# A change to a kernel

A Trainium2 kernel in raw Bass. Each change is traced through the code before it is run; then its result is given, and at the end why.

## The inputs

The reference program's inputs, by name, type and shape:

~~~text
x: float32 [32, 128, 128]
ctx_1024: float32 [32, 77, 128]
mask_BxS2_bk0: bool [32, 77]
L0_attn_w_qkv: float32 [384, 128]
L0_attn_w_out: float32 [128, 128]
L0_xattn_Wk: float32 [128, 128]
L0_xattn_Wv: float32 [128, 128]
L0_xattn_bv: float32 [128]
L0_xattn_Wq: float32 [128, 128]
L0_xattn_bq: float32 [128]
L0_xattn_Wo: float32 [128, 128]
L0_xattn_bo: float32 [128]
L0_ffn_router_kernel_DE: float32 [128, 8]
L0_ffn_kernel_gating_EDF: float32 [8, 128, 256]
L0_ffn_kernel_up_EDF: float32 [8, 128, 256]
L0_ffn_kernel_down_EFD: float32 [8, 256, 128]
L1_attn_P_q: float32 [16, 128, 64]
L1_attn_P_k: float32 [16, 128, 64]
L1_attn_P_v: float32 [16, 128, 64]
L1_attn_P_o: float32 [16, 128, 64]
L1_xattn_Wq: float32 [128, 128]
L1_xattn_bq: float32 [128]
L1_xattn_Wk: float32 [128, 128]
L1_xattn_bk: float32 [128]
L1_xattn_Wv: float32 [128, 128]
L1_xattn_bv: float32 [128]
L1_xattn_Wo: float32 [128, 128]
L1_xattn_bo: float32 [128]
L1_ffn_gate_w: float32 [128, 8]
L1_ffn_w1: float32 [8, 128, 512]
L1_ffn_b1: float32 [8, 512]
L1_ffn_w2: float32 [8, 512, 128]
L1_ffn_b2: float32 [8, 128]
L1_ffn_gamma: float32 [128]
L1_ffn_beta: float32 [128]
L2_attn_ln_g: float32 [128]
L2_attn_ln_b: float32 [128]
L2_attn_in_proj_w: float32 [512, 128]
L2_attn_conv_w: float32 [256, 1, 4]
L2_attn_conv_b: float32 [256]
L2_attn_x_proj_w: float32 [96, 256]
L2_attn_dt_proj_w: float32 [256, 64]
L2_attn_dt_proj_b: float32 [256]
L2_attn_A_log: float32 [256, 16]
L2_attn_D: float32 [256]
L2_attn_out_proj_w: float32 [128, 256]
L2_attn_dim_reduce_w: float32 [128, 256]
L2_attn_dim_reduce_b: float32 [128]
L2_attn_glu_w: float32 [256, 128]
L2_attn_glu_b: float32 [256]
L2_xattn_wq: float32 [128, 128]
L2_xattn_bq: float32 [128]
L2_xattn_wk: float32 [128, 128]
L2_xattn_bk: float32 [128]
L2_xattn_wv: float32 [128, 128]
L2_xattn_bv: float32 [128]
L2_xattn_wo: float32 [128, 128]
L2_xattn_bo: float32 [128]
L2_ffn_gate_w: float32 [128, 8]
L2_ffn_w0: float32 [128, 128]
L2_ffn_b0: float32 [128]
L2_ffn_w1: float32 [128, 128]
L2_ffn_b1: float32 [128]
L3_attn_Wq: float32 [128, 128]
L3_attn_bq: float32 [128]
L3_attn_Wk: float32 [128, 128]
L3_attn_bk: float32 [128]
L3_attn_Wv: float32 [128, 128]
L3_attn_bv: float32 [128]
L3_attn_Wo: float32 [128, 128]
L3_attn_bo: float32 [128]
L3_xattn_Wq: float32 [128, 128]
L3_xattn_Wkv: float32 [256, 128]
L3_xattn_Wout: float32 [128, 128]
L3_xattn_bout: float32 [128]
L3_ffn_w1: float32 [512, 128]
L3_ffn_conv_w: float32 [512, 1, 3]
L3_ffn_conv_b: float32 [512]
L3_ffn_w2: float32 [128, 512]
~~~

## The kernel

This version passes the check below. Parts that the changes do not touch are left out, as marked.

~~~python
from contextlib import ExitStack
import numpy as np
import concourse.bass as bass
from concourse import mybir
ALU = mybir.AluOpType
ACT = mybir.ActivationFunctionType
AX = mybir.AxisListType
F32 = mybir.dt.float32
BF16 = mybir.dt.bfloat16
U32 = mybir.dt.uint32
U8 = mybir.dt.uint8
B, T, D, C = 32, 128, 128, 77
# ... lines 13 to 15 left out
N = NB * T
# ... lines 17 to 19 left out
E = 8
# ... lines 21 to 43 left out
def rows_below(w):
    out = np.zeros((128, w.shape[1]), w.dtype)
# ... lines 46 to 48 left out
    half = DH // 2
# ... lines 50 to 54 left out
def maximum_picker():
    out = np.zeros((128, H), np.float32)
# ... lines 57 to 137 left out
SIGNALS = dict(
# ... lines 139 to 145 left out
    proj="PE: a projection is in PSUM", proj_a="ACT has taken a projection", proj_d="DVE has taken a projection",
    proj_p="Pool has finished a projection",
# ... lines 148 to 167 left out
def declare(nc, ins, out, cols, rows, ctx):
    m = SharedNames()
    m.ins, m.out, m.cols, m.rows = ins, out, cols, rows
# ... lines 171 to 185 left out
    m.xT = [sb(f"xT{s}", [128, N]) for s in range(STREAMS)]
# ... lines 187 to 198 left out
    def dram(name, n):
        return [nc.dram_tensor(f"{name}{s}", (ROWS, H, n), BF16, kind="Internal").ap() for s in range(STREAMS)]
    m.dq, m.dk, m.dkc = dram("query_parts", N), dram("key_parts", N), dram("context_key_parts", NC_)
    m.bank = [[ctx.enter_context(nc.psum_tensor(f"bank{s}{k}", [128, 512], F32)) for k in range(4)]
              for s in range(STREAMS)]
# ... lines 204 to 225 left out
class Attention:
    def __init__(self, m, key):
        self.key, self.m = key, m
        self.ctx = key.endswith("x")
        self.Tk = C if self.ctx else T
        self.wide = key == "L1a"
        self.single = key == "L0x"
        self.blocks = 4 if self.wide else 1
        self.pairs = 2 if self.wide else 1
        self.dh = DH1 if self.wide else D
        self.nh = 4 if self.wide else 1
        self.scale = float(self.dh) ** -0.5
        self.col = m.cols[key][1]
        self.units = 4 if self.wide else 2
# ... lines 240 to 242 left out
        self.early = [t for t, x in enumerate(self.tiles(0)) if self.ctx and x[0][0] in "kv"]
        tiles = self.tiles(0)
        self.main = [t for t in range(len(tiles)) if t not in self.early]
        self.before = 0.5 * len(self.main) + 1.2
    def time(self, tick):
        whole = self.before + self.period * self.blocks + 1
        return 0.05 + 0.945 * (tick + self.before) / whole
    def first_tick(self, t):
        return -self.before + 0.5 * self.main.index(t)
    def unit(self, tick, delay):
        block, k = divmod(tick - delay, self.period)
        return (block, k) if 0 <= block < self.blocks and k < self.units else None
    def next_tiles(self, tick):
        block, j = divmod(tick + 4, self.period)
        return (block, range(2 * j, 2 * j + 2)) if 1 <= block < self.blocks and j < 3 else (block, ())
    def finished(self, tick, delay=0):
        block, k = divmod(tick - delay + 1, self.period)
        return block - 1 if k == 0 and 1 <= block <= self.blocks else None
    def bank(self, t):
        if t in self.early:
            return (0, 1, 3)[self.early.index(t) % 3]
        return t % 2 if self.wide else (0, 1, 3, 2)[t % 4]
    def w(self, name, lo=0, hi=None):
        at, width = self.col[name]
        return self.m.W[self.key][:, at + lo:at + (width if hi is None else hi)]
    def q(self, s):
# ... lines 269 to 276 stand in the diff
        return v[:, :, 2 * int(kind[1]):2 * int(kind[1]) + 2, :] if self.wide else v
    def p(self, s, u):
        return cut(self.m.big[s], 4736 + 512 * (u % 3), self.items, self.Tk)
    def pT(self, s, u):
        return cut(self.m.big[s], 6272 + 512 * (u % 2), self.items, T)[0:self.Tk]
    def on(self, s):
        return cut(self.m.big[s], 1024 if self.wide else 7296, NB, self.nh, self.dh)
    def on_pair(self, s, pair):
        on = self.on(s)
        if self.wide:
            on = on[:, :, 2 * pair:2 * pair + 2, :]
        return on
    def cT(self, s, pair):
        return cut(self.m.big[s], 6272 + 512 * pair, N)
    def turn_tmp(self, s, k):
        return cut(self.m.big[s], 4736 + 512 * k, NB, T)
    def tiles(self, block):
        out = []
        if self.wide:
            for name, dst in (("q", self.q), ("k", self.k), ("v", None)):
                for pair in range(2):
                    lo = 128 * (2 * block + pair)
                    kind = "T" if dst else f"V{pair}"
                    out.append((name, kind, self.w(name, lo, lo + 128), None, (dst, pair)))
            return out
        for n, dst in (("q", self.q), ("k", self.k)):
            bias = self.w(n + "b") if n + "b" in self.col else None
            out.append((n, "C" if n == "k" else "T", self.w(n), bias, (dst, 0)))
        out.append(("v", "V", self.w("v"), None, None))
        return out
    def taker(self, t, kind):
        if t in self.early:
            return "proj_a"
        return "proj_a" if t % 2 == 0 else "proj_d"
    def last_taken(self, block):
        last = {}
        tiles = self.tiles(block)
        for t in self.early + [t for t in range(len(tiles)) if t not in self.early]:
            last[self.taker(t, tiles[t][1])] = t
        return last
# ... lines 317 to 325 stand in the diff
        return self.m.bank[s][3][:, 0:self.items * (self.dh + 1)].rearrange("p (a c) -> p a c", c=self.dh + 1)
    def on_slice(self, s, u):
        on = self.on(s)
        return on[:, :, u, :] if self.wide else on[:, 2 * u:2 * u + 2, 0, :]
def bias_picker(m, row, n):
    return m.sel3[0:96, row:row + 1].to_broadcast([96, n])
def attention_project_pe(pe, g, m, A, free, block, t):
    s = g.s
    name, kind, w, _bias, _dst = A.tiles(block)[t]
    k = A.bank(t)
    bank = m.bank[s][k]
    g.wait_free(pe, free, s, k)
    src = m.ctxT[s] if kind[0] == "C" or (kind[0] == "V" and A.ctx) else m.xT[s]
    if kind[0] == "V":
        brow = m.rows.get(A.key + "v")
        for b in range(NB):
            if brow is not None:
                pe.matmul(bank[0:A.Tk, 128 * b:128 * b + 128], bias_picker(m, brow, A.Tk), m.brow3[0:96, :],
                          start=True, stop=False)
            last = pe.matmul(bank[0:A.Tk, 128 * b:128 * b + 128],
                             src[:, b * A.Tk:(b + 1) * A.Tk], w, start=brow is None, stop=True)
    else:
        n = NC_ if kind[0] == "C" else N
        last = pe.matmul(bank[:, 0:n], w, src[:, 0:n], start=True, stop=True)
    last.then_inc(*g.one("proj", (A.key, block, t)))
    free[s, k] = (A.taker(t, kind), (A.key, block, t))
# ... lines 352 to 357 left out
def attention_pe(pe, g, m, A, free):
    s, ident = g.s, m.const["ident"]
    def turn_results(block):
        for pair in range(A.pairs):
            pe.wait_ge(*g.at("norm", (A.key, block, A.units - 1, "n")))
            g.wait_free(pe, free, s, 2 + pair)
            for b in range(NB):
                last = pe.transpose(m.bank[s][2 + pair][:, b * T:(b + 1) * T], A.on_pair(s, pair)[:, b, :], ident)
            last.then_inc(*g.one("ctx_tr", (A.key, block, pair)))
            free[s, 2 + pair] = ("ctx_a", (A.key, block, pair))
    def output(block):
        pe.wait_ge(*g.at("ctx_a", (A.key, block, A.pairs - 1)))
        if A.pairs == 1:
            g.wait_free(pe, free, s, 3)
        brow = m.rows.get(A.key + "o")
        for b in range(NB):
            dst = m.bank[s][3][:, b * D:(b + 1) * D]
            if brow is not None:
                pe.matmul(dst, bias_picker(m, brow, T), m.brow3[0:96, :], start=True, stop=False)
            for pair in range(A.pairs):
                at = 128 * (A.pairs * block + pair)
                last = pe.matmul(dst, A.cT(s, pair)[:, b * T:(b + 1) * T], A.w("o", at, at + 128),
                                 start=brow is None and pair == 0, stop=pair == A.pairs - 1)
        last.then_inc(*g.one("out", (A.key, block)))
        free[s, 3] = ("x_upd", (A.key, block))
    def scores(block, k):
# ... lines 384 to 389 stand in the diff
            q, kk, b, h = A.item(s, block, k, n)
            dst = m.bank[s][k % 2][:, n * A.Tk:(n + 1) * A.Tk]
            if A.wide:
                pe.matmul(dst, m.identb[:, :], m.causalb[:, :], start=True, stop=False)
            last = pe.matmul(dst, q, kk, start=not A.wide, stop=True)
        last.then_inc(*g.one("scores", (A.key, block, k)))
        free[s, k % 2] = ("shift", (A.key, block, k, "e"))
    def turn(block, u):
        pe.wait_ge(*g.at("prob", (A.key, block, u)))
        g.wait_free(pe, free, s, 2)
        for n in range(A.items):
            last = pe.transpose(m.bank[s][2][0:A.Tk, n * T:(n + 1) * T], A.p(s, u)[:, n, :], ident)
        last.then_inc(*g.one("turn", (A.key, block, u)))
        free[s, 2] = ("turned", (A.key, block, u))
    def values(block, u):
        pe.wait_ge(*g.at("turned", (A.key, block, u)))
        if u == 0 and block == 0:
            pe.wait_ge(*g.at("proj_p", (A.key, "ones")))
        g.wait_free(pe, free, s, 3)
# ... lines 409 to 418 left out
    for tick in range(-1, A.period * A.blocks + 1):
        block, tiles = A.next_tiles(tick)
        for t in tiles:
            yield A.time(tick + 0.5 * (t % 2))
            attention_project_pe(pe, g, m, A, free, block, t)
        if A.finished(tick) is not None:
            yield A.time(tick)
            turn_results(A.finished(tick))
        if A.finished(tick, 1) is not None:
            yield A.time(tick)
            output(A.finished(tick, 1))
        if A.unit(tick, 1):
            yield A.time(tick + 0.4)
            turn(*A.unit(tick, 1))
        if A.unit(tick, -1):
            yield A.time(tick + 0.4)
            scores(*A.unit(tick, -1))
        if A.unit(tick, A.lag - 1):
            yield A.time(tick + 0.8)
# ... lines 438 to 444 stand in the diff
    bank = m.bank[s][A.bank(t)]
# ... lines 446 to 451 stand in the diff
           .then_inc(*g.one("proj_a", (A.key, block, t)))
    else:
        n = NC_ if kind[0] == "C" else N
        act.activation(dst[0](s)[:, dst[1], :], bank[:, 0:n], ACT.Identity, bias=bias)\
           .then_inc(*g.one("proj_a", (A.key, block, t)))
def attention_early_act(act, g, m, A):
    yield 0.0
    if A.early:
        act.wait_ge(*g.at(*g.before))
    for t in A.early:
        attention_project_act(act, g, m, A, 0, t)
def attention_act(act, g, m, A):
    s = g.s
    def project(block, t):
        if A.taker(t, A.tiles(block)[t][1]) == "proj_a":
            attention_project_act(act, g, m, A, block, t)
    def exponentials(block, k):
        act.wait_ge(*g.at("shift", (A.key, block, k, "e")))
        act.activation(A.p(s, k), A.p(s, k), ACT.Exp, scale=A.scale)\
           .then_inc(*g.one("prob", (A.key, block, k)))
    def take_turned(block, u):
# ... lines 473 to 475 left out
        elif block >= 1:
            act.wait_ge(*g.at("out", (A.key, block - 1)))
        act.activation(A.pT(s, u).rearrange("p a b -> p (a b)"), m.bank[s][2][0:A.Tk, 0:A.items * T], ACT.Copy)\
           .then_inc(*g.one("turned", (A.key, block, u)))
    def take_results(block):
        for pair in range(A.pairs):
            act.wait_ge(*g.at("ctx_tr", (A.key, block, pair)))
            act.activation(A.cT(s, pair), m.bank[s][2 + pair][:, :], ACT.Copy)\
               .then_inc(*g.one("ctx_a", (A.key, block, pair)))
# ... lines 485 to 487 left out
    for tick in range(-2, A.period * A.blocks + 1):
# ... lines 489 to 491 left out
        block, tiles = A.next_tiles(tick)
        for t in tiles:
            yield A.time(tick + 0.5 + 0.5 * (t % 2))
            project(block, t)
        if A.unit(tick, 0):
            yield A.time(tick + 0.6)
            exponentials(*A.unit(tick, 0))
        if A.unit(tick, 1):
            yield A.time(tick + 0.9)
            take_turned(*A.unit(tick, 1))
def attention_dve(dve, g, m, A):
    s = g.s
    def project(block, t):
        name, kind, _w, bias, dst = A.tiles(block)[t]
        me = (A.key, block, t)
        bank = m.bank[s][A.bank(t)]
        dve.wait_ge(*g.at("proj", me))
        if block >= 1:
            dve.wait_ge(*g.at("pv" if kind[0] == "V" else "scores", (A.key, block - 1, A.units - 1)))
# ... lines 511 to 516 stand in the diff
            if bias is None:
                dve.tensor_copy(o, bank[:, 0:n]).then_inc(*g.one("proj_d", me))
            else:
                dve.tensor_scalar(o, bank[:, 0:n], bias, None, ALU.add).then_inc(*g.one("proj_d", me))
    def scores(k):
        return m.bank[s][k % 2][:, 0:A.items * A.Tk].rearrange("p (a c) -> p a c", c=A.Tk)
    def shift(block, k):
        me = (A.key, block, k)
        top = m.small[s][:, 4 * (k % 3):4 * (k % 3) + A.items]
        p, wide = A.p(s, k), [128, A.items, A.Tk]
        dve.wait_ge(*g.at("scores", me))
        if k >= 3:
            dve.wait_ge(*g.at("turn", (A.key, block, k - 3)))
        dve.tensor_reduce(top, scores(k), AX.X, ALU.max).then_inc(*g.one("shift", me + ("m",)))
        yield A.time(A.period * block + k + 0.4)
        dve.wait_ge(*g.at("shift", me + ("m",)))
        dve.tensor_tensor(p, scores(k), top[:, :, None].to_broadcast(wide), ALU.subtract)\
           .then_inc(*g.one("shift", me + ("e",)))
    def norm(block, u):
        me = (A.key, block, u)
        rec = m.small[s][:, 16 + 16 * (u % 2):16 + 16 * (u % 2) + A.items]
        dve.wait_ge(*g.at("pv", me))
        dve.reciprocal(rec, A.o(s)[:, :, A.dh]).then_inc(*g.one("norm", me + ("r",)))
        dve.wait_ge(*g.at("norm", me + ("r",)))
        if A.wide and block >= 1 and u == 0:
            dve.wait_ge(*g.at("ctx_tr", (A.key, block - 1, A.pairs - 1)))
        dve.tensor_tensor(A.on_slice(s, u), A.o(s)[:, :, 0:A.dh],
                          rec[:, :, None].to_broadcast([128, A.items, A.dh]), ALU.mult)\
           .then_inc(*g.one("norm", me + ("n",)))
    def add(block):
        dve.wait_ge(*g.at("out", (A.key, block)))
        if block >= 1:
            dve.wait_ge(*g.at("x_upd", (A.key, block - 1)))
# ... lines 550 to 555 stand in the diff
            project(0, t)
    for tick in range(-2, A.period * A.blocks + 1):
        if A.unit(tick, 0):
            yield A.time(tick)
            yield from shift(*A.unit(tick, 0))
        if A.unit(tick, A.lag):
            yield A.time(tick + 0.2)
            norm(*A.unit(tick, A.lag))
        if A.finished(tick, 1) is not None:
            yield A.time(tick + 0.5)
            add(A.finished(tick, 1))
        block, tiles = A.next_tiles(tick)
        for t in tiles:
            if A.taker(t, A.tiles(block)[t][1]) == "proj_d":
                yield A.time(tick + 0.5 + 0.5 * (t % 2))
                project(block, t)
def attention_pool(pool, g, m, A):
    s = g.s
    yield 0.04
    pool.memset(A.v(s)[:, :, :, A.dh:A.dh + 1].rearrange("p b h d -> p (b h) d"), 1.0)\
        .then_inc(*g.one("proj_p", (A.key, "ones")))
class Heads:
    def __init__(self, m, key):
        self.key, self.m = key, m
        self.ctx = key.endswith("x")
        self.Tk = C if self.ctx else T
        self.n = NB * self.Tk
        self.linear = key == "L0a"
        self.rotated = key == "L3a"
        self.masked = key == "L1x"
        self.rows = ROWS if self.masked else 72
        self.scale = float(DH) ** -0.5
        self.col = m.cols[key][1]
        self.units = 4 * H // 4
        self.x_lag = 0 if self.linear else 6
        self.pv_lag = self.x_lag + 2
        self.before = 7.0 if self.ctx else 10.0 if self.rotated else 9.0
        self.last = self.units + self.pv_lag + 2
        self.early = ["k", "v"] if self.ctx else []
        self.main = ["q"] if self.ctx else ["q", "qs", "k", "ks", "v"] if self.rotated else ["q", "k", "v"]
        self.bank = {}
        for i, name in enumerate(self.early):
            self.bank[name] = (0, 1)[i]
# ... lines 599 to 606 left out
    def time(self, tick):
        return 0.05 + 0.945 * (tick + self.before) / (self.before + self.last + 2.0)
    def split_at(self, i):
        return -self.before + (1.4 if self.linear or self.rotated else 0.4) + 1.0 * i
# ... lines 611 to 629 left out
        at, width = self.col[name]
        return self.m.W[self.key][:, at:at + width]
    def bias(self, name):
        return self.w(name + "b") if name + "b" in self.col else None
    def q(self, s):
        return cut(self.m.big[s], 0, 4096).bitcast(BF16).rearrange("p (h n) -> p h n", n=N)
    def k(self, s):
        return cut(self.m.big[s], 4096, H * self.n // 2).bitcast(BF16).rearrange("p (h n) -> p h n", n=self.n)
# ... lines 638 to 645 left out
    def cT(self, s):
        return cut(self.m.big[s], 8768, N)
    def parts(self, s, name):
        n = N if name == "q" else self.n
        at = 8768 if name == "q" else 9536
        return cut(self.m.big[s], at, 768).bitcast(BF16)[:, 0:3 * n].rearrange("p (i n) -> p i n", n=n)
    def whole(self, s, name, k=0):
        return cut(self.m.big[s], (0 if name == "q" else 4096) + 512 * k, N if name == "q" else self.n)
# ... lines 654 to 667 left out
def heads_project_pe(pe, g, m, A, free, name):
    s = g.s
    k = A.bank[name]
    bank = m.bank[s][k]
    src = m.ctxT[s] if A.ctx and name != "q" else m.xT[s]
    g.wait_free(pe, free, s, k)
    if name == "v":
        brow = m.rows.get(A.key + "v")
# ... lines 676 to 680 left out
        free[s, k] = ("proj_a", (A.key, "v"))
    else:
        n = A.n if name[0] == "k" else N
        last = pe.matmul(bank[:, 0:n], A.w(name), src[:, 0:n], start=True, stop=True)
        free[s, k] = ("proj_d", (A.key, name, "turned" if A.rotated else "phi" if A.linear else "rest"))
# ... lines 686 to 692 left out
def heads_pe(pe, g, m, A, free):
    s, ident = g.s, m.const["ident"]
    def columns(u):
        b = u % 4
        return [(4 * (u // 4) + n, slice(b * T, b * T + T), slice(b * A.Tk, b * A.Tk + A.Tk)) for n in range(4)]
# ... lines 698 to 701 left out
    def scores(u):
        stacks(u)
        g.wait_free(pe, free, s, A.bank["scores", u])
        bank = A.psum(s, ("scores", u))
        for n, (h, cq, ck) in enumerate(columns(u)):
            last = pe.matmul(bank[:, n * A.Tk:(n + 1) * A.Tk], A.q(s)[0:A.rows, h, cq], A.k(s)[0:A.rows, h, ck],
# ... lines 708 to 716 left out
    def shifted(u):
        if A.linear:
            stacks(u)
        elif u % 4 == 0:
            pe.wait_ge(*g.at("top_a", (A.key, u // 4)))
        g.wait_free(pe, free, s, A.bank["shifted", u])
        bank = A.psum(s, ("shifted", u))
        for n, (h, cq, ck) in enumerate(columns(u)):
            dst = bank[0:A.Tk, n * T:(n + 1) * T]
            last = pe.matmul(dst, A.k(s)[0:A.rows, h, ck], A.q(s)[0:A.rows, h, cq], start=True, stop=A.linear)
# ... lines 727 to 732 left out
    def values(u):
        pe.wait_ge(*g.at("prob_d" if A.linear else "prob", (A.key, u)))
        if u == 0:
            pe.wait_ge(*g.at("proj_a", (A.key, "v")))
            pe.wait_ge(*g.at("proj_p", (A.key, "ones")))
        if u % 4 == 0:
            g.wait_free(pe, free, s, 3)
        bank = m.bank[s][3]
# ... lines 741 to 765 left out
    def output():
        pe.wait_ge(*g.at("ctx_a", (A.key, 0, 0)))
        g.wait_free(pe, free, s, 3)
        brow = m.rows.get(A.key + "o")
# ... lines 770 to 776 left out
    for i, name in enumerate(A.main):
        yield A.time(-A.before + 0.5 * i)
# ... lines 779 to 781 left out
    for tick in range(0, A.last + 1):
        for what, u in A.steps(tick):
# ... lines 784 to 786 left out
            elif what == "top":
                yield A.time(tick + 0.1)
                maxima(u)
            elif what == "shifted":
                yield A.time(tick + 0.4)
                shifted(u)
            elif what == "pv":
                yield A.time(tick + 0.7)
                values(u)
            elif what == "back":
# ... lines 797 to 803 left out
def heads_values_act(act, g, m, A):
    s = g.s
    act.wait_ge(*g.at("proj", (A.key, "v")))
    bank = m.bank[s][A.bank["v"]]
    act.activation(A.v(s)[:, :, :, 0:DH], bank[0:A.Tk, :].rearrange("p (b h d) -> p b h d", b=NB, d=DH), ACT.Copy)\
       .then_inc(*g.one("proj_a", (A.key, "v")))
def heads_high_act(act, g, m, A, name):
    s = g.s
    parts = A.parts(s, name)
    if A.linear or A.rotated:
        if A.linear:
            act.wait_ge(*g.at("proj_d", (A.key, name, "phi")))
        else:
            act.wait_ge(*g.at("proj_p", (A.key, name)))
        ins = act.activation(parts[:, 0, :], A.whole(s, name), ACT.Copy)
    else:
        act.wait_ge(*g.at("proj", (A.key, name)))
        src = m.bank[s][A.bank[name]][:, 0:parts.shape[2]]
        if A.bias(name) is None:
            ins = act.activation(parts[:, 0, :], src, ACT.Copy)
        else:
            ins = act.activation(parts[:, 0, :], src, ACT.Identity, bias=A.bias(name))
    ins.then_inc(*g.one("proj_a", (A.key, name, "high")))
def heads_mid_act(act, g, m, A, name):
    s = g.s
    act.wait_ge(*g.at("proj_d", (A.key, name, "rest")))
    act.activation(A.parts(s, name)[:, 1, :], A.whole(s, name), ACT.Copy)\
       .then_inc(*g.one("proj_a", (A.key, name, "mid")))
def heads_early_act(act, g, m, A):
    yield 0.0
    if A.early:
        act.wait_ge(*g.at(*g.before))
# ... lines 836 to 839 left out
def heads_act(act, g, m, A):
    s = g.s
    def exponential(name):
        act.wait_ge(*g.at("proj", (A.key, name)))
        act.activation(A.whole(s, name), m.bank[s][A.bank[name]][:, 0:N], ACT.Exp)\
           .then_inc(*g.one("proj_a", (A.key, name, "exp")))
    def take_maxima(group):
# ... lines 847 to 849 left out
        act.activation(m.topT[s][0:ROWS, group % 2, :], A.psum(s, ("top", group))[:, :].bitcast(BF16)[0:ROWS, 0:T],
                       ACT.Copy).then_inc(*g.one("top_a", (A.key, group)))
# ... lines 852 to 857 left out
    def take_heads(group):
# ... lines 859 to 861 left out
        act.activation(A.oT(s).rearrange("p b t -> p (b t)"), m.bank[s][3][:, :], ACT.Copy)\
           .then_inc(*g.one("heads", (A.key, group)))
    def take_results():
        act.wait_ge(*g.at("ctx_tr", (A.key, 0, 0)))
        act.activation(A.cT(s), A.psum(s, ("results", 0))[:, :], ACT.Copy)\
           .then_inc(*g.one("ctx_a", (A.key, 0, 0)))
    names = [name for name in A.main if name in "qk"]
    for i, name in enumerate(names):
        if A.linear:
            yield A.time(-A.before + 0.5 * i + 0.3)
# ... lines 872 to 877 left out
    if "v" in A.main:
        yield A.time(-A.before + 4.0)
        heads_values_act(act, g, m, A)
    for tick in range(0, A.last + 1):
        for what, u in A.steps(tick):
# ... lines 883 to 885 left out
            elif what == "shifted" and not A.linear:
                yield A.time(tick + 0.7)
                probabilities(u)
            elif what == "pv" and u % 4 == 3:
                yield A.time(tick + 1.0)
                take_heads(u // 4)
            elif what == "results":
# ... lines 893 to 899 left out
def heads_rest_dve(dve, g, m, A, name):
    s = g.s
    parts = A.parts(s, name)
    dve.wait_ge(*g.at("proj_a", (A.key, name, "high")))
    if A.linear or A.rotated:
        ins = dve.tensor_tensor(A.whole(s, name), A.whole(s, name), parts[:, 0, :], ALU.subtract)
    else:
        src = m.bank[s][A.bank[name]][:, 0:parts.shape[2]]
        if A.bias(name) is None:
            ins = dve.tensor_tensor(A.whole(s, name), src, parts[:, 0, :], ALU.subtract)
        else:
            ins = dve.scalar_tensor_tensor(out=A.whole(s, name), in0=src, scalar=A.bias(name), in1=parts[:, 0, :],
                                           op0=ALU.add, op1=ALU.subtract)
    ins.then_inc(*g.one("proj_d", (A.key, name, "rest")))
def heads_low_dve(dve, g, m, A, name):
    s = g.s
    parts = A.parts(s, name)
    dve.wait_ge(*g.at("proj_a", (A.key, name, "mid")))
    dve.tensor_tensor(parts[:, 2, :], A.whole(s, name), parts[:, 1, :], ALU.subtract)\
       .then_inc(*g.one("proj_d", (A.key, name, "low")))
# ... lines 920 to 928 left out
def heads_dve(dve, g, m, A, base):
    s = g.s
    def phi(name):
        o, me = A.whole(s, name), (A.key, name)
        dve.wait_ge(*g.at("proj_a", me + ("exp",)))
        dve.tensor_scalar(o, o, 1.0, None, ALU.min).then_inc(*g.one("proj_d", me + ("min",)))
        dve.wait_ge(*g.at("proj_d", me + ("min",)))
        dve.scalar_tensor_tensor(out=o, in0=m.bank[s][A.bank[name]][:, 0:N], scalar=0.0, in1=o,
                                 op0=ALU.max, op1=ALU.add).then_inc(*g.one("proj_d", me + ("phi",)))
    def turned(name):
        n, k, table = name[0], len(name), A.w("cos" if len(name) == 1 else "sin")
        dve.wait_ge(*g.at("proj", (A.key, name)))
        dve.scalar_tensor_tensor(
            out=A.whole(s, n, k).rearrange("p (b t) -> p b t", t=T),
            in0=m.bank[s][A.bank[name]][:, :].rearrange("p (b t) -> p b t", t=T),
            scalar=A.bias(name), in1=table[:, None, :].to_broadcast([128, NB, T]),
            op0=ALU.add, op1=ALU.mult).then_inc(*g.one("proj_d", (A.key, name, "turned")))
# ... lines 946 to 960 left out
    def norm(group):
        me = (A.key, group)
        o, rec = A.o(s, group), A.rec(s, group)
        dve.wait_ge(*g.at("back", (A.key, group)))
        if A.linear:
            dve.tensor_scalar(rec, o[:, :, DH], 1e-6, None, ALU.max).then_inc(*g.one("norm", me + ("c",)))
            dve.wait_ge(*g.at("norm", me + ("c",)))
            dve.reciprocal(rec, rec).then_inc(*g.one("norm", me + ("r",)))
        else:
            dve.reciprocal(rec, o[:, :, DH]).then_inc(*g.one("norm", me + ("r",)))
        dve.wait_ge(*g.at("norm", me + ("r",)))
        dve.tensor_tensor(A.on(s)[:, :, 4 * group:4 * group + 4, :],
                          o[:, :, 0:DH].rearrange("p (b h) d -> p b h d", h=4),
                          rec.rearrange("p (b h) -> p b h", h=4)[:, :, :, None].to_broadcast([128, NB, 4, DH]),
                          ALU.mult).then_inc(*g.one("norm", me + ("n",)))
# ... lines 976 to 985 left out
    for i, name in enumerate(names):
        if A.linear:
            yield A.time(-A.before + 0.5 * i + 0.6)
            phi(name)
        if A.rotated:
            yield A.time(-A.before + 0.8 * i + 0.3)
            turned(name)
            yield A.time(-A.before + 0.8 * i + 0.6)
# ... lines 994 to 999 left out
    for tick in range(0, A.last + 1):
        for what, u in A.steps(tick):
# ... lines 1002 to 1004 left out
            elif what == "shifted" and A.linear:
                yield A.time(tick + 0.7)
                causal_products(u)
            elif what == "back":
# ... lines 1009 to 1012 left out
def heads_pool(pool, g, m, A):
    s = g.s
    yield 0.04
    pool.memset(A.v(s)[:, :, :, DH:DH + 1].rearrange("p b h d -> p (b h) d"), 1.0)\
        .then_inc(*g.one("proj_p", (A.key, "ones")))
    if A.rotated:
        for i, name in enumerate("qk"):
            yield A.time(-A.before + 0.8 * i + 0.9)
            pool.wait_ge(*g.at("proj_d", (A.key, name, "turned")))
            pool.wait_ge(*g.at("proj_d", (A.key, name + "s", "turned")))
            pool.tensor_tensor(A.whole(s, name), A.whole(s, name, 1), A.whole(s, name, 2), ALU.add)\
                .then_inc(*g.one("proj_p", (A.key, name)))
    if A.linear:
        return
    for group in range(4):
        yield A.time(4 * group + 3.7)
        top, rest, parts, me = A.top(s, group), A.rest(s), m.topp[s], (A.key, group)
# ... lines 1030 to 1032 left out
        pool.tensor_tensor(parts[:, 0:H], top, m.const["ones"][:, 0:H], ALU.mult).then_inc(*g.one("top_p", me + ("high",)))
        pool.wait_ge(*g.at("top_p", me + ("high",)))
        pool.tensor_tensor(rest, top, parts[:, 0:H], ALU.subtract).then_inc(*g.one("top_p", me + ("rest",)))
        pool.wait_ge(*g.at("top_p", me + ("rest",)))
        pool.tensor_tensor(parts[:, H:2 * H], rest, m.const["ones"][:, 0:H], ALU.mult).then_inc(*g.one("top_p", me + ("mid",)))
        pool.wait_ge(*g.at("top_p", me + ("mid",)))
        pool.tensor_tensor(parts[:, 2 * H:3 * H], rest, parts[:, H:2 * H], ALU.subtract)\
            .then_inc(*g.one("top_p", me + ("low",)))
def heads_write_sp(sp, g, m, A, name):
    s = g.s
    sp.wait_ge(*g.at("proj_d", (A.key, name, "low")))
    dst = A.dram(s, name)[0:72].rearrange("(i j d) h n -> (d h) i j n", i=3, j=3)
# ... lines 1045 to 1047 left out
def heads_read_sp(sp, g, m, A, name):
# ... lines 1049 to 1051 left out
    for half in range(2):
        h = slice(8 * half, 8 * half + 8)
        sp.dma_start(stack[0:A.rows, h, :], A.dram(s, name)[0:A.rows, h, :])\
# ... lines 1055 to 1076 left out
def norm_dve(dve, g, m, key, src, dst, made=None):
# ... lines 1078 to 1081 left out
    elif g.before is None:
        dve.wait_ge(m.s_xin[s], g.loads())
    else:
        dve.wait_ge(*g.at(*g.before))
    for b in range(NB):
        last = dve.bn_stats(m.st[s][:, b, :], src[s][:, b, :])
# ... lines 1088 to 1092 left out
        last = dve.bn_aggr(m.mv[s][:, b, :], m.st[s][:, b, :])
# ... lines 1094 to 1101 left out
        last = dve.tensor_scalar(dst[s][:, b, :], src[s][:, b, :], m.mv[s][:, b, 0:1], m.rs[s][:, b:b + 1],
                                 ALU.subtract, ALU.mult)
# ... lines 1104 to 1106 left out
    yield 0.03 if key in (k + "i" for k in NESTED) else 0.01
# ... lines 1108 to 1119 left out
        last = pe.transpose(m.bank[s][2][:, b * T:(b + 1) * T], src[s][:, b, :], m.const["ident"])
    last.then_inc(*g.one("ln_tr", key))
    free[s, 2] = ("ln_xT", key)
def turn_act(act, g, m, key, gain=None, shift=None):
# ... lines 1124 to 1126 left out
    if gain is None:
        act.activation(m.xT[s][:, :], m.bank[s][2][:, :], ACT.Copy).then_inc(*g.one("ln_xT", key))
    else:
        act.activation(m.xT[s][:, :], m.bank[s][2][:, :], ACT.Identity, bias=shift, scale=gain)\
# ... lines 1131 to 1133 left out
        self.m, self.key = m, key
        at = m.cols[key][1]["r"][0]
# ... lines 1136 to 1146 left out
        last = pe.matmul(m.bank[s][3][:, E * b:E * b + E], m.xT[s][:, b * T:(b + 1) * T], R.w,
                         start=True, stop=True)
# ... lines 1149 to 1161 left out
def router_dve(dve, g, m, R):
# ... lines 1163 to 1167 left out
    wide = lambda v: v[:, :, None].to_broadcast([128, NB, E])
# ... lines 1169 to 1181 left out
    step("shift", dve.tensor_tensor(p(s), R.logits(s), wide(a1(s)), ALU.subtract))
# ... lines 1183 to 1190 left out
    step("p", dve.tensor_tensor(p(s), p(s), wide(a2(s)), ALU.mult))
# ... lines 1192 to 1195 left out
        last = dve.max(top(s)[:, b, :], p(s)[:, b, :])
# ... lines 1197 to 1201 left out
        last = dve.max_index(m.idx[s][:, b, :], top(s)[:, b, :], p(s)[:, b, :])
# ... lines 1203 to 1211 left out
        step("one", dve.tensor_scalar(a2(s), a1(s), 1.0, None, ALU.add))
# ... lines 1213 to 1218 left out
    elif R.key == "L1f":
        yield router_time(R.key, 8)
        step("two", dve.tensor_tensor(a1(s), top(s)[:, :, 1], top(s)[:, :, 0], ALU.add))
# ... lines 1222 to 1241 left out
    step("e0", dve.tensor_tensor(cw(s), eight, wide(idx(s)[:, :, 0]), ALU.is_equal))
    yield router_time(R.key, 12)
    step("e1", dve.tensor_tensor(tmp(s), eight, wide(idx(s)[:, :, 1]), ALU.is_equal))
    yield router_time(R.key, 13)
    after("e1")
    step("f0", dve.tensor_tensor(cw(s), cw(s), wide(w(s)[:, :, 0]), ALU.mult))
    yield router_time(R.key, 13)
    step("f1", dve.tensor_tensor(tmp(s), tmp(s), wide(w(s)[:, :, 1]), ALU.mult))
# ... lines 1250 to 1252 left out
class Experts:
    def __init__(self, m, key):
        self.m, self.key = m, key
# ... lines 1256 to 1260 left out
        at = self.col[name][0]
        return self.m.W[self.key][:, at + lo:at + hi]
    def h(self, s, e, f):
        return cut(self.m.big[s], 2048 * (e % 2) + 512 * f, N)
    def gate(self, s, t):
        return cut(self.m.big[s], 4096 + 512 * (t % 2), N)
    def cwT(self, s):
        return cut(self.m.big[s], 5120, N)[0:E]
    def time(self, e, f):
        return 0.2 + 0.8 * (e * self.ft + f) / ((E + 1) * self.ft)
# ... lines 1271 to 1318 left out
def experts_act(act, g, m, X):
    s = g.s
    if not X.gated:
        yield 0.18
        act.wait_ge(*g.at("ff_pe", (X.key, "cwT")))
        act.activation(X.cwT(s), m.bank[s][0][0:E, :], ACT.Copy).then_inc(*g.one("ff_a", (X.key, "cwT")))
    turn = 0
    for e in range(E):
        for f in range(X.ft):
# ... lines 1328 to 1335 left out
            else:
# ... lines 1337 to 1339 left out
                act.activation(X.h(s, e, f), m.bank[s][turn % 3][:, :], ACT.Gelu, bias=X.w("b1", t, t + 1))\
                   .then_inc(*g.one("ff_a", (X.key, e, f)))
            turn += 2 if X.gated else 1
def experts_dve(dve, g, m, X):
# ... lines 1344 to 1355 left out
    for e in range(E + 1):
# ... lines 1357 to 1368 left out
        if e >= 1:
# ... lines 1370 to 1373 left out
            elif not X.gated:
# ... lines 1375 to 1380 left out
class Mamba:
    def __init__(self, m):
        self.m, self.key = m, "L2a"
        self.col = m.cols["L2a"][1]
    def w(self, name, lo=0, hi=None):
        at, width = self.col[name]
# ... lines 1387 to 1389 left out
    def sz(self, s, half):
        return cut(self.m.big[s], 1072 + 512 * half, N)
    def u(self, s, half):
        return cut(self.m.big[s], 2096 + 512 * half, N)
    def dl(self, s, half):
        return cut(self.m.big[s], 3120 + 512 * half, N)
    def du(self, s, half):
        return cut(self.m.big[s], 4144 + 512 * half, N)
    def parts(self, s):
        return cut(self.m.big[s], 5168, 256).bitcast(BF16)[0:96]
    def dA(self, s, half):
        return cut(self.m.big[s], 5424 + 512 * half, N)
    def h(self, s, k):
        return self.m.xn[s].rearrange("p b d -> p (b d)") if k == 3 else cut(self.m.big[s], 6448 + 512 * k, N)
# ... lines 1404 to 1411 left out
    def at(self, way, part):
        return 0.06 + 0.45 * (way + part)
# ... lines 1414 to 1418 left out
def mamba_pe(pe, g, m, M, free):
# ... lines 1420 to 1432 left out
        for half in range(2):
# ... lines 1434 to 1438 left out
        for half in range(2):
# ... lines 1440 to 1445 left out
        for half in range(2):
# ... lines 1447 to 1479 left out
        for half in range(2):
# ... lines 1481 to 1489 left out
        last = pe.matmul(m.bank[s][1][:, :], M.w("dim", 128 * way, 128 * way + 128), M.mo(s, way),
                         start=way == 0, stop=way == 1)
# ... lines 1492 to 1495 left out
    row = m.rows["glu"]
    for pair in range(2):
        bank = m.bank[s][2 + pair]
        g.wait_free(pe, free, s, 2 + pair)
        for b in range(2):
            for part in range(2):
                dst = bank[:, 256 * b + 128 * part:256 * b + 128 * part + 128]
                pe.matmul(dst, bias_picker(m, row + part, T), m.brow3[0:96, :], start=True, stop=False)
                at = (2 * pair + b) * T
                last = pe.matmul(dst, M.u(s, 0)[:, at:at + T], M.w("glu", 128 * part, 128 * part + 128),
                                 start=False, stop=True)
        last.then_inc(*g.one("mb_pe", ("glu", pair)))
        free[s, 2 + pair] = ("mb_d", ("prod", pair))
def mamba_act(act, g, m, M):
    s = g.s
    for half in range(2):
# ... lines 1512 to 1515 left out
    for way in range(2):
        for half in range(2):
            yield M.at(way, 0.04)
            act.wait_ge(*g.at("mb_d", ("conv", way, half, DC - 1)))
            act.activation(M.u(s, half), M.u(s, half), ACT.Silu, bias=M.w("convb", half, half + 1))\
               .then_inc(*g.one("mb_a", ("u", way, half)))
        act.wait_ge(*g.at("mb_pe", ("xdt", way)))
        act.activation(M.dtT(s), m.bank[s][1][0:DTR, :], ACT.Copy).then_inc(*g.one("mb_a", ("dtT", way)))
        for half in range(2):
            yield M.at(way, 0.065 + 0.005 * half)
            act.wait_ge(*g.at("mb_d", ("abs", way, half)))
            act.activation(M.dl(s, half), M.dl(s, half), ACT.Exp, bias=M.w("dtb", half, half + 1))\
               .then_inc(*g.one("mb_a", ("exp", way, half)))
        for half in range(2):
            yield M.at(way, 0.08)
            act.wait_ge(*g.at("mb_a", ("exp", way, half)))
            act.activation(M.dl(s, half), M.dl(s, half), ACT.Ln, bias=1.0)\
# ... lines 1533 to 1546 left out
        act.activation(M.mo(s, way), m.bank[s][0][:, :], ACT.Copy).then_inc(*g.one("mb_a", ("mo", way)))
    yield 0.967
    act.wait_ge(*g.at("mb_pe", "dim"))
    act.activation(M.u(s, 0), m.bank[s][1][:, :], ACT.Gelu, bias=M.w("dimb"))\
       .then_inc(*g.one("mb_a", "gelu"))
    for pair in range(2):
        yield 0.98
        act.wait_ge(*g.at("mb_pe", ("glu", pair)))
        act.activation(cut(m.big[s], 2608 + 256 * pair, 2, T),
                       m.bank[s][2 + pair][:, :].rearrange("p (b c t) -> p b c t", b=2, c=2)[:, :, 1, :],
                       ACT.Sigmoid).then_inc(*g.one("mb_a", ("sig", pair)))
# ... lines 1558 to 1560 left out
    for half in range(2):
        for at in (0, T + 3):
            last = pool.memset(M.xi(s, half)[:, :, at:at + 3], 0.0)
    last.then_inc(*g.one("mb_p", "pad"))
def mamba_dve(dve, g, m, M):
    s = g.s
    for half in range(2):
# ... lines 1568 to 1606 left out
        for half in range(2):
# ... lines 1608 to 1612 left out
        for half in range(2):
# ... lines 1614 to 1618 left out
        for half in range(2):
# ... lines 1620 to 1624 left out
        for half in range(2):
# ... lines 1626 to 1629 left out
        for half in range(2):
# ... lines 1631 to 1657 left out
        for half in range(2):
# ... lines 1659 to 1666 left out
        for half in range(2):
# ... lines 1668 to 1671 left out
    for pair in range(2):
        yield 0.99
        dve.wait_ge(*g.at("mb_a", ("sig", pair)))
        dve.tensor_tensor(cut(m.big[s], 4144 + 256 * pair, 2, T),
                          m.bank[s][2 + pair][:, :].rearrange("p (b c t) -> p b c t", b=2, c=2)[:, :, 0, :],
                          cut(m.big[s], 2608 + 256 * pair, 2, T), ALU.mult)\
           .then_inc(*g.one("mb_d", ("prod", pair)))
# ... lines 1679 to 1681 left out
def maps_pe(pe, g, m, free):
    s = g.s
    col = m.cols["L2f"][1]
    for k in range(2):
# ... lines 1686 to 1688 left out
        for b in range(NB):
            dst = m.bank[s][k][:, b * D:(b + 1) * D]
            pe.matmul(dst, bias_picker(m, m.rows[f"L2f{k}"], T), m.brow3[0:96, :], start=True, stop=False)
# ... lines 1692 to 1695 left out
def maps_act(act, g, m):
    s = g.s
    for k in range(2):
        yield router_time("L2f", 3)
        act.wait_ge(*g.at("ff_pe", ("L2f", k)))
        act.activation(cut(m.big[s], 512 * k, N), m.bank[s][k][:, :], ACT.Silu)\
# ... lines 1702 to 1716 left out
class Quantised:
# ... lines 1718 to 1721 left out
        at, width = self.col[name]
# ... lines 1723 to 1729 left out
    def qT(self, s):
        return cut(self.m.big[s], 4640, 1024).bitcast(BF16).rearrange("p (j n) -> p j n", n=N)
# ... lines 1732 to 1735 left out
    def time(self, b, part):
        return 0.48 + 0.12 * (b + part)
# ... lines 1738 to 1780 left out
def quantised_act(act, g, m, Q):
    s = g.s
    for j in range(4):
        yield 0.06 + 0.01 * j
        act.wait_ge(*g.at("qf_pe", ("h", j)))
        act.activation(Q.hp(s, j)[:, :, 1:T + 1], m.bank[s][j % 2][:, :].rearrange("p (b t) -> p b t", t=T),
                       ACT.Copy).then_inc(*g.one("qf_a", ("h", j)))
    for j in range(4):
        yield 0.16 + 0.06 * j
        act.wait_ge(*g.at("qf_d", ("conv", j, 2)))
        act.activation(Q.hs(s, j), Q.hs(s, j), ACT.Silu, bias=Q.w("convb", j, j + 1))\
           .then_inc(*g.one("qf_a", ("hs", j)))
    for b in range(NB):
        yield Q.time(b, 0.85)
        act.wait_ge(*g.at("qf_pe", ("back", b)))
        act.activation(Q.qT(s)[:, :, b * T:(b + 1) * T],
                       m.bank[s][2][:, :].bitcast(BF16)[:, 0:512].rearrange("p (j t) -> p j t", t=T),
                       ACT.Copy).then_inc(*g.one("qf_a", ("qT", b)))
# ... lines 1799 to 1802 left out
        for at in (0, T + 1):
# ... lines 1804 to 1831 left out
        last = dve.tensor_scalar(Q.xq(s)[:, b, :], m.xn[s][:, b, :], Q.sm(s, 1, b), 127.0, ALU.mult, ALU.min)
# ... lines 1833 to 1840 left out
        last = dve.tensor_scalar(Q.xq(s)[:, b, :], Q.xq(s)[:, b, :], ROUND, Q.sm(s, 2, b),
                                 ALU.subtract, ALU.mult)
# ... lines 1843 to 1900 left out
        last = dve.scalar_tensor_tensor(out=m.x[s][:, b, :], in0=m.bank[s][3][:, b * D:(b + 1) * D],
                                        scalar=Q.sm(s, 8, b), in1=m.x[s][:, b, :], op0=ALU.mult, op1=ALU.add)
    last.then_inc(*g.one("x_upd", "L3f"))
class Gauge:
    def __init__(self, m, numbers, s):
        self.m, self.numbers, self.s = m, numbers, s
        self.i, self.ahead = None, 0
        self.before = None
        self.made = {}
        self.free = {}
    def start(self, i, ahead, before):
        self.i, self.ahead, self.before = i, ahead, before
        if before is None:
            self.made, self.free = {}, {}
    def at(self, signal, name):
        return self.m.sem[self.s][signal], self.numbers.value(signal, name, self.i, self.ahead)
    def one(self, signal, name):
        self.made[signal] = self.made.get(signal, 0) + 1
        self.numbers.count(signal, name, self.made[signal])
        return self.m.sem[self.s][signal], 1
# ... lines 1921 to 1945 left out
    if key in ("L0f", "L1f"):
# ... lines 1947 to 1949 left out
    if key in ("L2a", "L3f"):
# ... lines 1951 to 1954 left out
    for key in keys:
# ... lines 1956 to 1967 left out
def run_passes(engine, m, numbers, sublayer, unrolled=None):
# ... lines 1969 to 1985 left out
def write_program(nc, m, numbers):
    A = {key: Attention(m, key) for key in ("L0x", "L1a")}
    S = {key: Heads(m, key) for key in HEADS}
# ... lines 1989 to 1992 left out
    at = m.cols["const"][1]
# ... lines 1994 to 1996 left out
    with nc.Block() as block:
# ... lines 1998 to 2098 left out
        def _(sp):
# ... lines 2100 to 2108 left out
            sp.dma_start(raw_bias_rows(m), m.ins["rows"]).then_inc(m.s_rows, 16)
# ... lines 2110 to 2141 left out
def build(nc, ins, out, cols, rows, known):
    with ExitStack() as ctx:
        m = declare(nc, ins, out, cols, rows, ctx)
# ... lines 2145 to 2155 left out
def setup_act(act, m):
    act.wait_ge(m.s_w["const"], 16)
    act.wait_ge(m.s_w["L2a"], 16)
    at = m.cols["L2a"][1]["alog"][0]
    act.activation(m.Aneg[:, :], m.W["L2a"][:, at:at + 2 * NS], ACT.Exp).then_inc(m.s_pre_a, 1)
    act.wait_ge(m.s_pre_a, 1)
    act.activation(m.Aneg[:, :], m.Aneg[:, :], ACT.Copy, scale=-1.0).then_inc(m.s_pre_a, 1)
# ... lines 2163 to 2218 left out
        for dst, src in ((m.dq[s], filler(m, "q")), (m.dkc[s], filler(m, "k"))):
# ... lines 2220 to 2231 left out
        last = pool.memset(m.topp[s][:, :], 0.0)
    last.then_inc(m.s_pre_p, 1)
def kernel(**inputs):
# ... lines 2235 to 2240 left out
        at, where = 0, {}
# ... lines 2242 to 2247 left out
    rows, stack = {}, []
    for name, a in bias_rows(w).items():
        rows[name] = len(stack)
        stack += list(a.reshape(-1, 128))
    third = rows_below(np.stack(stack))[:32]
    arrays["rows"] = np.concatenate([third, third, third])
# ... lines 2254 to 2258 left out
    for _ in range(2):
        nc = bacc.Bacc("TRN2", target_bir_lowering=False, num_devices=1)
        ins = {n: nc.dram_tensor(n, a.shape, U8 if n == "mask" else F32, kind="ExternalInput").ap()
               for n, a in arrays.items()}
        out = nc.dram_tensor("out", (B, T, D), F32, kind="ExternalOutput").ap()
        known = build(nc, ins, out, cols, rows, known)
    r = run_bass_kernel_spmd(nc, [arrays], core_ids=[0])
    return r.results[0]["out"]
~~~

## The check

Each version is built for the chip and then run in the instruction-level simulator with its race detector on. The run must end, and the outputs must be finite and agree with the reference within bounds. A version can fail by a data race, a semaphore race, a deadlock, NaN or inf, wrong values, a read of memory that it has not written, or a refusal by the build. The simulator fills memory that was never written with NaN and refuses most reads of bytes that still belong to an earlier tile. The race detector takes semaphore waits and drains, with what follows from them, as order. Queue order serves between TensorE's matmuls and transposes, except in the row-tile case below; on another engine it does not order a compute instruction's write after an earlier compute instruction's read, whatever the distance. It also counts as data races, when nothing orders them, two engines on one PSUM bank and 32-partition quadrant, reads included; two matmuls from different row tiles of one tiling mode into one bank and quadrant; and two Pool instructions in which different Q7 cores both read or both write the same 16 partitions, the cores being counted from each operand's start partition. A wait on an engine's compute instruction covers its earlier compute instructions. Most reads of SBUF or PSUM bytes last written under another tensor's name are refused, padding included.

## Change 1, to the kernel above

~~~diff
--- before.py
+++ after.py
@@ -269,8 +269,10 @@
         return cut(self.m.big[s], 0, 4, N)
     def k(self, s):
         return cut(self.m.big[s], 2048, 4, NC_ if self.ctx else N)
+    def k_half(self, s, pair, half):
+        return self.k(s)[64 * half:64 * half + 64, 2 * pair + half, :]
     def v(self, s):
-        at = 3584 if self.wide else 4096
+        at = 8192 if self.wide else 4096
         return cut(self.m.big[s], at, NB, self.nh, self.dh + 1)[0:self.Tk]
     def v_part(self, s, kind):
         v = self.v(s)[:, :, :, 0:self.dh]
@@ -317,9 +319,7 @@
     def item(self, s, block, u, n):
         q, k = self.q(s), self.k(s)
         if self.wide:
-            half = 64 * (u % 2)
-            return (q[half:half + 64, u // 2, n * T:(n + 1) * T],
-                    k[half:half + 64, u // 2, n * T:(n + 1) * T], n, u)
+            return q[:, u // 2, n * T:(n + 1) * T], k[:, u, n * T:(n + 1) * T], n, u
         b = 2 * u + n
         return q[:, 0, b * T:(b + 1) * T], k[:, 0, b * C:(b + 1) * C], b, 0
     def o(self, s):
@@ -384,6 +384,8 @@
         if k == 0:
             for taker, t in A.last_taken(block).items():
                 pe.wait_ge(*g.at(taker, (A.key, block, t)))
+            if A.wide and block == 0:
+                pe.wait_ge(*g.at("proj_d", (A.key, "zeros")))
         if free[s, k % 2][0] not in ("proj_a", "proj_d"):
             g.wait_free(pe, free, s, k % 2)
         for n in range(A.items):
@@ -438,7 +440,7 @@
             values(*A.unit(tick, A.lag - 1))
 def attention_project_act(act, g, m, A, block, t):
     s = g.s
-    _name, kind, _w, bias, dst = A.tiles(block)[t]
+    name, kind, _w, bias, dst = A.tiles(block)[t]
     act.wait_ge(*g.at("proj", (A.key, block, t)))
     if block >= 1:
         act.wait_ge(*g.at("pv" if kind[0] == "V" else "scores", (A.key, block - 1, A.units - 1)))
@@ -446,6 +448,11 @@
     if kind[0] == "V":
         act.activation(A.v_part(s, kind), bank[0:A.Tk, :].rearrange("p (b h d) -> p b h d", b=NB, d=A.dh), ACT.Copy)\
            .then_inc(*g.one("proj_a", (A.key, block, t)))
+    elif A.wide and name == "k":
+        for half in range(2):
+            rows = slice(64 * half, 64 * half + 64)
+            last = act.activation(A.k_half(s, dst[1], half), bank[rows, 0:N], ACT.Copy)
+        last.then_inc(*g.one("proj_a", (A.key, block, t)))
     elif bias is None:
         n = NC_ if kind[0] == "C" else N
         act.activation(dst[0](s)[:, dst[1], :], bank[:, 0:n], ACT.Copy)\
@@ -511,6 +518,11 @@
         if kind[0] == "V":
             dve.tensor_copy(A.v_part(s, kind), bank[0:A.Tk, :].rearrange("p (b h d) -> p b h d", b=NB, d=A.dh))\
                .then_inc(*g.one("proj_d", me))
+        elif A.wide and name == "k":
+            for half in range(2):
+                rows = slice(64 * half, 64 * half + 64)
+                last = dve.tensor_copy(A.k_half(s, dst[1], half), bank[rows, 0:N])
+            last.then_inc(*g.one("proj_d", me))
         else:
             n = NC_ if kind[0] == "C" else N
             o = dst[0](s)[:, dst[1], :]
@@ -550,6 +562,10 @@
         dve.tensor_tensor(m.x[s].rearrange("p b d -> p (b d)"), m.bank[s][3][:, :],
                           m.x[s].rearrange("p b d -> p (b d)"), ALU.add)\
            .then_inc(*g.one("x_upd", (A.key, block)))
+    if A.wide:
+        yield A.time(-A.before)
+        dve.memset(A.k(s)[64:128, 0:4:2, :], 0.0)
+        dve.memset(A.k(s)[0:64, 1:4:2, :], 0.0).then_inc(*g.one("proj_d", (A.key, "zeros")))
     for t in A.main:
         if A.taker(t, A.tiles(0)[t][1]) == "proj_d":
             yield A.time(A.first_tick(t) + 0.5)
~~~

### Trace

1. Hunks in order.
 - `k_half`: new view of `big[s]`, 64 partitions of one head column block of `k`. `v`: wide base 3584 becomes 8192.
 - `item`: wide operands become all 128 partitions, `k` indexed by unit `u`.
 - PE `scores`: extra wait on `proj_d`, name `(key, "zeros")`, block 0, k == 0.
 - ACT projection: wide "k" becomes two 64-partition copies from PSUM with one increment.
 - DVE projection: the same split.
 - DVE start: two memsets in `k`, one `proj_d` increment.

2. Sizes for L1a. B=32 with T=128; `take_results` fills 512 columns with NB*T, so N=512 and NB=4. `half = 64 * (u % 2)` in the old code gives dh=64, and nh=4. In `big[s]`, in fp32 words: q pairs 0 and 1 take 0..1024; `on` takes 1024 + 4·4·64 = 1024..2048; `k` takes 2048 + 4·512 = 2048..4096; p takes 4736 + 3·512 = 4736..6272; pT and cT take 6272..7296; v takes 8192 + 4·4·65 = 8192..9232.

3. Does the grown `k` meet anything? Formerly only pairs 0 and 1 were used, 2048..3072, and v began at 3584. Now all four slots are live up to 4096. The old v would have been overlapped from 3584, which is what the move to 8192 removes. No printed L1a view lies in 3072..4096 besides `k`. q is declared with four slots (0..2048), but `dst[1]` is only 0 or 1, so `on` is not touched.

4. Is 9232 inside `big`? `Heads.parts` cuts 768 words at 9536, ending at 10304. That is the same tensor, so the new v fits.

5. Do zeros and projections cover `k` exactly once? Zeros: partitions 64..127 of slots 0 and 2, then partitions 0..63 of slots 1 and 3. `k_half(s, pair, half)`: pair 0 half 0 is partitions 0..63 of slot 0; pair 0 half 1 is 64..127 of slot 1; pair 1 gives slots 2 and 3 likewise. The sets are disjoint and together are the whole of `k`. So an ACT copy (t=2) may run beside the DVE memset without sharing a byte, and blocks 1 to 3 rewrite only the non-zero halves; the zeros last the sublayer.

6. Values. Unit u uses `q[:, u // 2, ...]`, which holds head 2(u//2) in partitions 0..63 and the next head in 64..127. `k[:, u, ...]` is non-zero only in half u % 2. For u=0: q slot 0 against k slot 0, lower half real, upper half 0. For u=1: q slot 0, k slot 1, upper half real. For u=3: q slot 1, k slot 3, upper half. The sum over 128 rows equals the old 64-row dot product provided the other q rows are finite. Both q tiles copy all 128 partitions, t=0 by ACT and t=1 by DVE.

7. Are they written before PE reads? `taker` gives even t to ACT and odd t to DVE. `last_taken` therefore ends at proj_a t=4 and proj_d t=5. PE waits for both at k == 0, and a wait covers earlier instructions of that engine: t=0, 2 on ACT and t=1, 3 on DVE. Only the last of each pair of half copies increments, and the same rule covers the first.

8. Is the "zeros" count right? `one` numbers increments in emission order. The memset generator yields `A.time(-A.before)` = 0.05; the first DVE projection, t=1, yields `first_tick(1) + 0.5`, later. So "zeros" precedes the L1a projections on the one engine that raises `proj_d`. Its increment hangs on the second memset, covering the first. The later t=5 wait has a higher value, so the extra wait on zeros is already met whenever that one is. The memsets themselves wait for nothing, so no cycle arises.

9. Could the memset hit the prior sublayer's reads? `Experts.h` of L0f lies at 0..1024 and 2048..3072 and is read by PE, so 2048..3072 overlaps. `norm_dve` contains `dve.wait_ge(*g.at(*g.before))`; its yield and the merge loop are left out. Should `g.before` name the earlier `dn_d`, DVE itself made that update after waiting for PE's output, which comes after the h reads. Moreover, t=1's projection waits on `proj`, but comes after the memset and does not help it. The ordering thus rests on DVE's own wait for PE's output, wherever normalisation is emitted.

10. New v bytes. Writers: Pool "ones" at 0.04, ACT t=4, DVE t=5. The two copies follow PE's projection, hence the whole normalisation. Experts views reach only cwT, 5120..5632, so the previous expert sublayer does not use 8192..9232. Heads views such as cT (8768..9280) do, in other sublayers. Pool's memset prints no wait of its own; its start wait is in the omitted lines of `norm_pool`. The old v from 3584 overlapped Experts views, so the move takes Pool off those bytes and adds no overlap with Experts.

11. After L1a, Heads writes q parts at 8768..9536, over the tail of v. The q high copy waits for the next projection, which depends on the next normalisation, so after the last `x_upd`. That follows `out`, the `ctx_tr` transposes and `norm`, which waited for `pv`: PE's last read of v. For the next sublayer's early work, `heads_early_act` waits on `g.before`.

12. Block turnover. At block 1, the ACT and DVE k copies still wait `scores` of (block 0, unit 3) before writing, and V copies wait `pv` of unit 3. PE program order makes these cover all earlier units. The last trip, block 3, has the same waits.

13. PSUM. Tile t=2 is in bank 0 and t=3 in bank 1; each is read by one engine. Both halves are read before the single increment that frees the bank, so PE cannot overwrite after half 0. Start partitions 0 and 64 agree between source and destination, and fp32 output goes to SBUF.

14. Operand legality. The memset pattern on 64 partitions has two slots at step 1024 words and 512 contiguous; partition is dim 0 alone. The PE call has 128-row q and k with `identb`/`causalb` still first with `start=True`. The Trainium skill's PSUM page says such a start clears bits over the bank's quadrants. Unit k fills n = 0..3 in turn, each finished by its second matmul before the next start, so clearing bits loses no partial sum. All these matmuls now use full rows, so different row tiles no longer meet in the bank.

15. Weighing. Coverage, values, counts and block reuse close. The riskiest access is the early DVE memset over 2048..4096, closed by DVE's own earlier wait for PE's output. A data race there would be the first alternative; the forecast is a pass.

Verdict before the run: it passes the check (chance of passing: 85 in 100).

### Result

The version passed the check. It also gave the right result on a Trainium2 chip.

## Why change 1 passed

A near version failed with a data race:

~~~text
RaceCondition: Serialization hazard (Pool instruction with Q7 core 4 writing SBUF partitions 64-79 then Pool instruction with Q7 core 0 writing SBUF partitions 64-79): the earlier instruction is Pool instruction #18 and engine Pool is only synchronized with Pool instructions through #16 when the current instruction issues; two Q7 cores both reading, or both writing, the same 16 SBUF partitions at the same time can corrupt data and hang the Pool engine (seen on trn2 hardware). Make the Pool engine wait for the earlier instruction's completion before it issues the current one.
Earlier instruction:
[cut]
~~~

From that version to this one:

~~~diff
--- before.py
+++ after.py
@@ -386,5 +386,5 @@
                 pe.wait_ge(*g.at(taker, (A.key, block, t)))
             if A.wide and block == 0:
-                pe.wait_ge(*g.at("proj_p", (A.key, "zeros")))
+                pe.wait_ge(*g.at("proj_d", (A.key, "zeros")))
         if free[s, k % 2][0] not in ("proj_a", "proj_d"):
             g.wait_free(pe, free, s, k % 2)
@@ -563,4 +563,8 @@
                           m.x[s].rearrange("p b d -> p (b d)"), ALU.add)\
            .then_inc(*g.one("x_upd", (A.key, block)))
+    if A.wide:
+        yield A.time(-A.before)
+        dve.memset(A.k(s)[64:128, 0:4:2, :], 0.0)
+        dve.memset(A.k(s)[0:64, 1:4:2, :], 0.0).then_inc(*g.one("proj_d", (A.key, "zeros")))
     for t in A.main:
         if A.taker(t, A.tiles(0)[t][1]) == "proj_d":
@@ -587,9 +591,4 @@
     pool.memset(A.v(s)[:, :, :, A.dh:A.dh + 1].rearrange("p b h d -> p (b h) d"), 1.0)\
         .then_inc(*g.one("proj_p", (A.key, "ones")))
-    if A.wide:
-        for pair in range(2):
-            pool.memset(A.k(s)[64:128, 2 * pair, :], 0.0)
-            last = pool.memset(A.k(s)[0:64, 2 * pair + 1, :], 0.0)
-        last.then_inc(*g.one("proj_p", (A.key, "zeros")))
 class Heads:
     def __init__(self, m, key):
~~~

The zeroing of `k` could most easily have broken the change, because the new operands start at partition 64 as well as at 0. The passing version gives both memsets to DVE: `dve.memset(A.k(s)[64:128, 0:4:2, :], 0.0)` and `dve.memset(A.k(s)[0:64, 1:4:2, :], 0.0)`. They share no byte with each other or with any `k_half` copy. PE meets them through `proj_d` "zeros", numbered below the tile 5 value that PE also awaits.

In the near version Pool did the zeroing, straight after its "ones" memset with no wait. The deciding rule comes from the message: two Q7 cores writing the same 16 partitions need an intervening wait on Pool. Cores are counted from the operand's start, so core 4 on partitions 64-79 means an operand starting at 0, and core 0 there means one starting at 64. Of the printed L1a Pool memsets, only "ones" starts at 0 and reaches past 64; `A.k(s)[0:64, ...]` stops at core 3. The pair is thus likely "ones", then `A.k(s)[64:128, 2 * pair, :]`, although the two lie at different addresses. The Trainium skill's GPSIMD page agrees that consecutive Pool instructions are no barrier between cores. On DVE no Q7 cores take part.

The trace in hindsight. Steps 5, 6 and 8 decided it: the zeros and projections cover `k` once, the full-row product equals the old one, and "zeros" is counted before the projections on DVE. Recounted: `k` ends at 4096, `p` at 6272, v at 9232, and the Heads parts at 10304.



Step 9 rested on left-out lines: `g.before` and DVE's wait for PE's output. Step 10 likewise left Pool's start to omitted lines. The pass settles in the simulator that neither raises a race. The trace never asked why the zeroing sits on DVE rather than Pool, which is where the near version failed.

To carry over. When a change adds memsets on part of the partitions, check which engine runs them: on Pool, compare each operand's start partition with its unwaited Pool neighbours, because cores are counted from that start and two of them may then write the same 16 partitions even at different addresses.
